# Splitting the background load of the last four input tiles across two steps of the SP queue

A Trainium2 kernel in raw Bass, reviewed for correctness before it was run.

## The reference

~~~python
import numpy as np
import jax
import jax.numpy as jnp
def _softmax(x, axis=-1):
    return jax.nn.softmax(x, axis=axis)
def _gelu(x):
    return jax.nn.gelu(x, approximate=True)
def _silu(x):
    return jax.nn.silu(x)
def _sigmoid(x):
    return jax.nn.sigmoid(x)
def _layernorm(x, axis=-1, eps=1e-05):
    m = jnp.mean(x, axis=axis, keepdims=True)
    v = jnp.var(x, axis=axis, keepdims=True)
    return (x - m) / jnp.sqrt(v + eps)
def _scatter_add(tgt, idx, src, axis=0):
    return tgt.at[idx].add(src)
def _segment_sum(src, seg, n):
    return jax.ops.segment_sum(src, seg, n)
kernel_name = 'mk_decoder_postln_d1_seqx_r8_3fd1f5'
def setup_inputs(seed: int=0):
    np.random.seed(seed)
    _w = jnp.asarray
    def _rec_inputs():
        import jax
        import jax.numpy as jnp
        _rk = jax.random.key(seed)
        x = 7.22e-05 + 1 * jax.random.normal(jax.random.fold_in(_rk, 1), (16, 128, 128), jnp.float32)
        _lenS = 128 - jax.random.randint(jax.random.fold_in(_rk, 7), (16,), 0, max(1, 128 // 4) + 1, jnp.int32)
        _lenS2 = 128 - jax.random.randint(jax.random.fold_in(_rk, 8), (16,), 0, max(1, 128 // 4) + 1, jnp.int32)
        _ctx_1024P = jax.random.normal(jax.random.fold_in(_rk, 11), (16, 16, 128), jnp.float32)
        _ctx_1024c = jax.random.dirichlet(jax.random.fold_in(_rk, 511), 0.3 * jnp.ones((16,), jnp.float32), (16, 128))
        _ctx_1024t = jnp.einsum('bsk,bkd->bsd', _ctx_1024c, _ctx_1024P)
        _ctx_1024t = _ctx_1024t * jax.lax.rsqrt(jnp.mean(jnp.square(_ctx_1024t)) + 1e-12) * 0.953939
        ctx_1024 = 4.13588e-05 + 0.999923 * (_ctx_1024t + 0.3 * jax.random.normal(jax.random.fold_in(_rk, 611), (16, 128, 128), jnp.float32))
        return (x, ctx_1024)
    x, ctx_1024 = _rec_inputs()
    def _L0_attn_setup():
        import jax, jax.numpy as jnp
        import numpy as np
        B, S, D = (2, 256, 128)
        H = 16
        HD = D // H
        SCALE = HD ** (-0.5)
        def _rope_tables(seq_len, dim, dtype=jnp.float32):
            inv_freq = 1.0 / 10000.0 ** (jnp.arange(0, dim, 2, dtype=jnp.float32) / dim)
            t = jnp.arange(seq_len, dtype=jnp.float32)
            freqs = t[:, None] * inv_freq[None, :]
            return (jnp.cos(freqs).astype(dtype), jnp.sin(freqs).astype(dtype))
        def _apply_rope(x, cos, sin):
            half = x.shape[-1] // 2
            x1, x2 = (x[..., :half], x[..., half:])
            c = cos[None, None, :, :]
            s = sin[None, None, :, :]
            rx1 = x1 * c - x2 * s
            rx2 = x1 * s + x2 * c
            return jnp.concatenate([rx1, rx2], axis=-1)
        key = jax.random.key(seed)
        k1, k2, k3 = jax.random.split(key, 3)
        x = jax.random.normal(k1, (B, S, D), dtype=jnp.float32)
        w_qkv = jax.random.normal(k2, (3 * D, D), dtype=jnp.float32) * D ** (-0.5)
        w_out = jax.random.normal(k3, (D, D), dtype=jnp.float32) * D ** (-0.5)
        b_out = jnp.zeros((D,), dtype=jnp.float32)
        return {'x': x, 'w_qkv': w_qkv, 'w_out': w_out, 'b_out': b_out}
    _L0_attn_all = _L0_attn_setup()
    _L0_attn_in = {k: v for k, v in _L0_attn_all.items() if k in ('w_qkv', 'w_out', 'b_out')}
    del _L0_attn_all
    def _L0_xattn_setup():
        import jax, jax.numpy as jnp
        import numpy as np
        D_MODEL = 128
        HEADS = 16
        D_HEAD = D_MODEL // HEADS
        SEQ = 256
        C = 2
        K_TOP = int(C * np.log(SEQ))
        key = jax.random.key(seed)
        ks = jax.random.split(key, 5)
        s = 0.02
        return {'Q': jax.random.normal(ks[0], (4, SEQ, D_MODEL), jnp.float32), 'K': jax.random.normal(ks[1], (4, SEQ, D_MODEL), jnp.float32), 'V': jax.random.normal(ks[2], (4, SEQ, D_MODEL), jnp.float32), 'Wq': jax.random.normal(ks[3], (D_MODEL, D_HEAD), jnp.float32) * s, 'bq': jnp.zeros((D_HEAD,), jnp.float32), 'Wout': jax.random.normal(ks[4], (HEADS * D_HEAD, D_MODEL), jnp.float32) * s, 'bout': jnp.zeros((D_MODEL,), jnp.float32)}
    _L0_xattn_all = _L0_xattn_setup()
    _L0_xattn_in = {k: v for k, v in _L0_xattn_all.items() if k in ('Wq', 'bq', 'Wout', 'bout')}
    del _L0_xattn_all
    def _L0_ffn_setup():
        import jax, jax.numpy as jnp
        import numpy as np
        D_MODEL = 128
        N_EXPERTS = 8
        TOP_K = 2
        LN_EPS = 1e-05
        key = jax.random.key(seed)
        ks = jax.random.split(key, 8)
        B, S, d, E = (2, 256, D_MODEL, N_EXPERTS)
        f = 2 * d
        s_in = 0.02
        return {'x': jax.random.normal(ks[0], (B, S, d), jnp.float32), 'Wg': jax.random.normal(ks[1], (d, E), jnp.float32) * s_in, 'bg': jnp.zeros((E,), jnp.float32), 'W1': jax.random.normal(ks[2], (E, d, f), jnp.float32) * s_in, 'b1': jnp.zeros((E, f), jnp.float32), 'W2': jax.random.normal(ks[3], (E, f, d), jnp.float32) * s_in, 'b2': jnp.zeros((E, d), jnp.float32), 'gamma': jnp.ones((d,), jnp.float32), 'beta': jnp.zeros((d,), jnp.float32)}
    _L0_ffn_all = _L0_ffn_setup()
    _L0_ffn_in = {k: v for k, v in _L0_ffn_all.items() if k in ('Wg', 'bg', 'W1', 'b1', 'W2', 'b2', 'gamma', 'beta')}
    del _L0_ffn_all
    return {'x': x, 'ctx_1024': ctx_1024, 'L0_attn_w_qkv': _L0_attn_in['w_qkv'], 'L0_attn_w_out': _L0_attn_in['w_out'], 'L0_attn_b_out': _L0_attn_in['b_out'], 'L0_xattn_Wq': _L0_xattn_in['Wq'], 'L0_xattn_bq': _L0_xattn_in['bq'], 'L0_xattn_Wout': _L0_xattn_in['Wout'], 'L0_xattn_bout': _L0_xattn_in['bout'], 'L0_ffn_Wg': _L0_ffn_in['Wg'], 'L0_ffn_bg': _L0_ffn_in['bg'], 'L0_ffn_W1': _L0_ffn_in['W1'], 'L0_ffn_b1': _L0_ffn_in['b1'], 'L0_ffn_W2': _L0_ffn_in['W2'], 'L0_ffn_b2': _L0_ffn_in['b2'], 'L0_ffn_gamma': _L0_ffn_in['gamma'], 'L0_ffn_beta': _L0_ffn_in['beta']}
def reference(x, ctx_1024, L0_attn_w_qkv, L0_attn_w_out, L0_attn_b_out, L0_xattn_Wq, L0_xattn_bq, L0_xattn_Wout, L0_xattn_bout, L0_ffn_Wg, L0_ffn_bg, L0_ffn_W1, L0_ffn_b1, L0_ffn_W2, L0_ffn_b2, L0_ffn_gamma, L0_ffn_beta):
    import jax
    import jax.numpy as jnp
    def _L0_attn_ref(x, w_qkv, w_out, b_out):
        import jax, jax.numpy as jnp
        import numpy as np
        B, S, D = (2, 256, 128)
        H = 16
        HD = D // H
        SCALE = HD ** (-0.5)
        def _rope_tables(seq_len, dim, dtype=jnp.float32):
            inv_freq = 1.0 / 10000.0 ** (jnp.arange(0, dim, 2, dtype=jnp.float32) / dim)
            t = jnp.arange(seq_len, dtype=jnp.float32)
            freqs = t[:, None] * inv_freq[None, :]
            return (jnp.cos(freqs).astype(dtype), jnp.sin(freqs).astype(dtype))
        def _apply_rope(x, cos, sin):
            half = x.shape[-1] // 2
            x1, x2 = (x[..., :half], x[..., half:])
            c = cos[None, None, :, :]
            s = sin[None, None, :, :]
            rx1 = x1 * c - x2 * s
            rx2 = x1 * s + x2 * c
            return jnp.concatenate([rx1, rx2], axis=-1)
        b, s, d = x.shape
        qkv = jnp.einsum('bsd,ed->bse', x, w_qkv)
        qkv = qkv.reshape(b, s, 3, H, HD).transpose(2, 0, 3, 1, 4)
        q, k, v = (qkv[0], qkv[1], qkv[2])
        cos, sin = _rope_tables(s, HD, x.dtype)
        q = _apply_rope(q, cos, sin)
        k = _apply_rope(k, cos, sin)
        scores = jnp.einsum('bhsd,bhtd->bhst', q, k) * SCALE
        attn = jax.nn.softmax(scores, axis=-1)
        out = jnp.einsum('bhst,bhtd->bhsd', attn, v)
        out = out.transpose(0, 2, 1, 3).reshape(b, s, d)
        return jnp.einsum('bsd,ed->bse', out, w_out) + b_out
    def _L0_xattn_ref(Q, K, V, Wq, bq, Wout, bout):
        import jax, jax.numpy as jnp
        import numpy as np
        D_MODEL = 128
        HEADS = 16
        D_HEAD = D_MODEL // HEADS
        SEQ = 256
        C = 2
        K_TOP = int(C * np.log(SEQ))
        B, L, _ = Q.shape
        q = (Q @ Wq + bq).transpose(0, 2, 1)
        k_ = (K @ Wq + bq).transpose(0, 2, 1)
        v = (V @ Wq + bq).transpose(0, 2, 1)
        Qf = jnp.fft.fft(q.astype(jnp.complex64))
        Kf = jnp.fft.fft(k_.astype(jnp.complex64))
        corr = jnp.real(jnp.fft.ifft(Qf * jnp.conj(Kf)))
        corr = corr.mean(axis=(0, 1))
        W_topk, I_topk = jax.lax.top_k(corr, K_TOP)
        W_topk = jax.nn.softmax(W_topk)
        def body(R, ws):
            w, shift = ws
            return (R + w * jnp.roll(v, -shift, axis=-1), None)
        R3, _ = jax.lax.scan(body, jnp.zeros_like(v), (W_topk, I_topk))
        R = jnp.broadcast_to(R3[:, None], (B, HEADS, D_HEAD, L)).reshape(B, L, HEADS * D_HEAD)
        return R @ Wout + bout
    def _L0_ffn_ref(x, Wg, bg, W1, b1, W2, b2, gamma, beta):
        import jax, jax.numpy as jnp
        import numpy as np
        D_MODEL = 128
        N_EXPERTS = 8
        TOP_K = 2
        LN_EPS = 1e-05
        logits = jnp.einsum('bsd,de->bse', x, Wg) + bg
        topk_vals, topk_idx = jax.lax.top_k(logits, TOP_K)
        topk_w = jax.nn.softmax(topk_vals, axis=-1)
        h = jax.nn.relu(jnp.einsum('bsd,edf->bsef', x, W1) + b1)
        eo = jnp.einsum('bsef,efd->bsed', h, W2) + b2
        sel = jnp.take_along_axis(eo, topk_idx[..., None], axis=2)
        mixed = jnp.sum(sel * topk_w[..., None], axis=2)
        y = mixed + x
        mu = jnp.mean(y, axis=-1, keepdims=True)
        var = jnp.mean(jnp.square(y - mu), axis=-1, keepdims=True)
        return gamma * (y - mu) * jax.lax.rsqrt(var + LN_EPS) + beta
    x = _layernorm(x + _L0_attn_ref(x, L0_attn_w_qkv, L0_attn_w_out, L0_attn_b_out), axis=-1)
    x = _layernorm(x + _L0_xattn_ref(x, ctx_1024, ctx_1024, L0_xattn_Wq, L0_xattn_bq, L0_xattn_Wout, L0_xattn_bout), axis=-1)
    x = _layernorm(x + _L0_ffn_ref(x, L0_ffn_Wg, L0_ffn_bg, L0_ffn_W1, L0_ffn_b1, L0_ffn_W2, L0_ffn_b2, L0_ffn_gamma, L0_ffn_beta), axis=-1)
    return x
_drawn_inputs = setup_inputs
def setup_inputs(seed=0):
    import zlib
    import numpy as np
    out = dict(_drawn_inputs(seed))
    spreads = {'L0_attn_b_out': (0.0, 0.1),
     'L0_xattn_bq': (0.0, 0.1),
     'L0_xattn_bout': (0.0, 0.1),
     'L0_ffn_bg': (0.0, 0.36),
     'L0_ffn_b1': (0.0, 0.8),
     'L0_ffn_b2': (0.0, 0.1),
     'L0_ffn_gamma': (1.0, 0.2),
     'L0_ffn_beta': (0.0, 0.1)}
    factors = {'L0_ffn_W1': 3.581, 'L0_ffn_W2': 2.78}
    for name, (base, spread) in spreads.items():
        noise = np.random.default_rng([zlib.crc32(name.encode()), seed]).standard_normal(out[name].shape)
        drawn = base * np.exp(spread * noise) if base else spread * noise
        out[name] = jnp.asarray(drawn.astype(out[name].dtype))
    for name, factor in factors.items():
        out[name] = (out[name] * factor).astype(out[name].dtype)
    return out
~~~

## The kernel before

This version passed the check below.

Parts that the change does not touch are left out, as marked.

~~~python
from contextlib import ExitStack
import concourse.bass as bass
import numpy as np
from concourse import mybir
ALU = mybir.AluOpType
ACT = mybir.ActivationFunctionType
AX_X = mybir.AxisListType.X
F32 = mybir.dt.float32
BF16 = mybir.dt.bfloat16
F32R = mybir.dt.float32r
U32 = mybir.dt.uint32
P = 128
B = 16
S = P
D = P
H, HD = 16, 8
SCALE = HD ** -0.5
QUAD = 4
WIDE = 32
SLOT = 64
PIECES = 6
MROW = PIECES * HD
K_AT = H * SLOT + 2 * HD
STACK = K_AT + H * SLOT
XC = 8
NF = S // 2 + 1
TOPK = int(2 * np.log(256))
E, FF = 8, 256
CH = FF // P
NCH = E * CH
G = 4
GT = B // G
EPS = 1e-5
SELECTED = -1.0e30
WARM_UP = 7
QKV = 3 * D + 2 * XC
DEEP = 4
Q_AHEAD = 13
HALF = GT // 2
LOADS = ((0, 1), (1, 4), (4, 8), (8, 12), (12, 16))
TURNED_Q = 3
ROPE_DVE = 2
def constant_tables():
    f32 = np.float32
    inv_freq = (f32(1.0) / f32(10000.0) ** (np.arange(0, HD, 2, dtype=f32) / f32(HD))).astype(f32)
    angle = np.arange(S, dtype=f32)[:, None] * inv_freq[None, :]
    cos, sin = np.cos(angle).astype(f32), np.sin(angle).astype(f32)
    turn = 2 * np.pi * np.outer(np.arange(S), np.arange(NF)) / S
    weight = np.where((np.arange(NF) == 0) | (np.arange(NF) == S // 2), 1.0, 2.0) / (S * B * XC)
    tables = {
        "rope_cos": np.concatenate([cos, cos], 1),
        "rope_sin": np.concatenate([-sin, sin], 1),
        "eps": np.full((P, GT), EPS),
        "minus_half": np.full((P, GT), -0.5),
        "expert_no": np.tile(np.arange(E), (P, GT)),
        "ident": np.eye(P),
        "dft": np.concatenate([np.cos(turn), np.sin(turn)], 1),
        "idft": np.concatenate([np.cos(turn.T), np.sin(turn.T)], 1),
        "idft_mean": np.concatenate([weight[:, None] * np.cos(turn.T), weight[:, None] * np.sin(turn.T)], 1),
    }
    out = {}
    for name, t in tables.items():
        full = np.zeros((P, t.shape[1]), f32)
        full[: t.shape[0]] = t
        out[name] = full
    return out
def table_columns():
    at, cols = 0, {}
    for name, t in constant_tables().items():
        cols[name] = (at, at + t.shape[1])
        at += t.shape[1]
    return cols, at
def wait(eng, sem, value):
    if isinstance(value, int) and value <= 0:
        return
    eng.wait_ge(sem, value)
def build_program(nc, a, out):
    with ExitStack() as ctx:
        def sb(name, shape, dt=F32):
            return ctx.enter_context(nc.sbuf_tensor(name, shape, dt))
        def sem(name):
            return ctx.enter_context(nc.semaphore(name))
        score_pair = ctx.enter_context(nc.psum_tensor("score_pair", [P, 1024], F32))
        scoreT_pair = ctx.enter_context(nc.psum_tensor("scoreT_pair", [P, 1024], F32))
        bank = [score_pair[:, 0:512], score_pair[:, 512:1024], scoreT_pair[:, 0:512], scoreT_pair[:, 512:1024]]
        bank += [ctx.enter_context(nc.psum_tensor(f"bank{i}", [P, 512], F32)) for i in range(4, 8)]
        qkv_bank, turn_bank, pv_bank, out_bank = bank[4:8]
        later_bank = [bank[i] for i in (0, 1, 0, 1, 2, 3, 0, 1, 2, 3, 0, 1, 2, 3, 0, 1)]
        def hidden_bank(g, c):
            return later_bank[c] if g else bank[c % 4]
        first_x2T_bank = (pv_bank, qkv_bank)
        first_cross_bank = (turn_bank, bank[0])
        ASIDE = (13, 15)
        def sum_bank(n):
            return qkv_bank if n in ASIDE else pv_bank
        def same_bank_before(n):
            return max([i for i in range(n) if (i in ASIDE) == (n in ASIDE)], default=-1)
        expert_bank = bank[4:6] + bank[2:4]
        cols, n_cols = table_columns()
        table = sb("table", [P, n_cols])
        def tab(name, p=P):
            return table[0:p, cols[name][0]:cols[name][1]]
        ident = tab("ident")
        ident16 = sb("ident16", [P, P], BF16)
        head_ones = sb("head_ones", [P, QUAD * WIDE])
        wqkv = sb("wqkv", [P, 3 * D + XC])
        wo = sb("wo", [P, D + XC])
        xwq = sb("xwq", [P, XC])
        xwo = sb("xwo", [P, D])
        bias = sb("bias", [P, 4, D])
        B_OUT, GAMMA, BETA, CROSS_OUT = range(4)
        bq_row = sb("bq_row", [1, XC])
        constant_row = sb("constant_row", [1, NF])
        small_b = sb("small_b", [P, 2 * XC])
        xbq = small_b[:, XC:2 * XC]
        mean_w = sb("mean_w", [P, P])
        turned_w = sb("turned_w", [P, 2, P])
        gate_b = sb("gate_b", [P, E])
        gate_w = sb("gate_w", [P, E])
        w1 = sb("w1", [P, E * FF])
        w1_part = sb("w1_part", [P, 2, E * FF], F32R)
        b1 = sb("b1", [P, NCH])
        w2 = sb("w2", [P, NCH, D])
        b2d = sb("b2d", [3 * GT * E, GT, D])
        b2_part = sb("b2_part", [3 * GT * E, GT, D], F32R)
        gate_w_part = sb("gate_w_part", [P, 2, E], F32R)
        early = sb("early", [P, NCH * GT * P])
        hT = early[:, :].rearrange("p (c n) -> p c n", c=NCH)
        xT, cT = (early[:, i * B * S:(i + 1) * B * S].rearrange("p (n s) -> p n s", n=B) for i in range(2))
        prob = [early[:, i * B * S:(i + 1) * B * S].rearrange("p (i j s) -> p i j s", i=QUAD, j=QUAD) for i in range(2, 4)]
        x_ext = sb("x_ext", [P, B, D + 2 * XC])
        rot = sb("rot", [P, 2, 2 * D])
        qk = sb("qk", [P, 2 * D])
        rest = sb("rest", [P, 2 * D])
        stack = [sb(f"stack{i}", [P, STACK], BF16) for i in range(2)]
        kT_all = sb("kT_all", [P, DEEP, H // 2, S], BF16)
        qT_all = sb("qT_all", [P, DEEP, H // 2, S], BF16)
        kT, qT = ([t[:, i, :, :] for i in range(DEEP)] for t in (kT_all, qT_all))
        x_kept = qT_all[:, :, :, :].rearrange("p g c s -> p (g c s)").bitcast(F32).rearrange("p (g n d) -> p g n d", g=G, n=GT)
        rowmax = sb("rowmax", [P, H])
        mstack = sb("mstack", [P, P], BF16)
        mT = [sb(f"mT{i}", [P, S], BF16) for i in range(2)]
        qkv_all = sb("qkv_all", [P, B, QKV])
        v_pad = [sb(f"v_pad{i}", [P, QUAD, QUAD, WIDE]) for i in range(2)]
        rden = sb("rden", [P, S])
        attnT = sb("attnT", [P, S])
        y1 = [sb(f"y1{i}", [P, D + XC]) for i in range(DEEP)]
        st1 = [sb(f"st1{i}", [P, 6]) for i in range(2)]
        mv1 = [sb(f"mv1{i}", [P, 2]) for i in range(DEEP)]
        ve1 = sb("ve1", [P, 1])
        rs1 = [sb(f"rs1{i}", [P, 1]) for i in range(DEEP)]
        x1_all = sb("x1_all", [P, B, D + XC])
        kf = sb("kf", [NF, 2, 2, P])
        prod = sb("prod", [NF, 2, 2 * P])
        reim = sb("reim", [NF, 2])
        part = sb("part", [NF, 2, P])
        lag = sb("lag", [NF, 2, P])
        left = sb("left", [P, 2, S])
        best = sb("best", [P, 16])
        nmax = sb("nmax", [P, 1])
        expc = sb("expc", [P, S])
        expk = sb("expk", [P, TOPK])
        ksum = sb("ksum", [P, 1])
        krec = sb("krec", [P, 1])
        wsel = sb("wsel", [P, S])
        mix = sb("mix", [P, D])
        vx = early[:, 0:B * D].rearrange("p (g n h c) -> p g n h c", g=G, n=GT, h=H)
        y2 = sb("y2", [P, GT, D])
        st2 = sb("st2", [P, GT, 6])
        mv2 = sb("mv2", [P, GT, 2])
        ve2 = sb("ve2", [P, GT])
        sd = sb("sd", [P, 5])
        warm = sb("warm", [P, 6])
        z_sums = sb("z_sums", [P, 2, GT - 1])
        rs2 = sb("rs2", [P, GT])
        x2 = sb("x2", [P, GT, D])
        x2b = sb("x2b", [P, G, GT * D])
        x2T_part = sb("x2T_part", [P, 2, GT * P], F32R)
        logit = sb("logit", [P, GT, E])
        top = sb("top", [P, GT, E])
        idx = sb("idx", [P, GT, E], U32)
        idxf = sb("idxf", [P, GT, 2])
        gap = sb("gap", [P, GT])
        egap = sb("egap", [P, GT])
        den = sb("den", [P, GT])
        gw = sb("gw", [P, 2, GT])
        hot = sb("hot", [P, 2, GT, E])
        hotw = sb("hotw", [P, 2, GT, E])
        gate = sb("gate", [P, G, GT * E])
        gate_part = sb("gate_part", [P, 3, GT * E], F32R)
        gateT = sb("gateT", [3 * GT * E, P], F32R)
        acc = x_ext[:, :, 0:D].rearrange("p (g n) d -> p g n d", g=G)
        x1b = x1_all[:, :, 0:D].rearrange("p (g n) d -> p g n d", g=G)
        vk_all = x_ext[:, :, D + XC:D + 2 * XC]
        odd_sum = sb("odd_sum", [P, 2, D])
        st3 = sb("st3", [P, GT, 6])
        mv3 = sb("mv3", [P, GT, 2])
        ve3 = sb("ve3", [P, GT])
        rs3 = sb("rs3", [P, GT])
        yn = sb("yn", [P, GT, D])
        z = sb("z", [P, GT, D])
        st4 = sb("st4", [P, GT, 6])
        mv4 = sb("mv4", [P, GT, 2])
        ve4 = sb("ve4", [P, GT])
        rs4 = sb("rs4", [P, GT])
        res = bass.AP(qkv_all, 0, [[B * QKV, P], [GT * D, G], [D, GT], [1, D]])
        names = """attn_w cross_w cross_b small_tables first_ident late_tables proj_w bout_in rows_ready w1_in w2_in late_w b2_blocks ident_cast apart cleared ones_ready q_tr q_T v_cleared b2_clear
            mean_ready col_mean flat_w turned turned_kept folded fold_w fold_b
            qkv qkv_kept rope_prod qk_rot hi rest_ready mid mid_copy lo k_tr k_T score maxed max_rows m_tr m_T
            scoreT prob_ready pv v_padded rden_ready attn_T proj xb_ready xe_ready y1_sum y1_stats y1_aggr ve1_ready rs1_ready
            x1_ready x1b_ready
            k_freq kf_ready q_freq spec_sum spec_part lag_ready corr_ready topk
            expc_ready expk_ready krec_ready circ_ready mix_ready mix_kept
            vx_ready x_out x_kept y2_sum first_sums y2_stats y2_aggr ve2_ready rs2_ready x2_ready x2b_ready x2_tr x2T_high x2T_low w1_high w1_low
            logit_ready route gap_ready egap_ready gate_ready gate_tr gateT_ready b2_mixed acc_ready
            hidden hT_ready experts summed added gate_split last_yn last_z last_res b2_high b2_low gate_w_high gate_w_low stored
            y3_stats y3_aggr ve3_ready rs3_ready yn_ready z_ready z_stats z_aggr ve4_ready rs4_ready
            res_ready nmax_ready z_mean z_square last_sd1 last_rs1 first_sd2 first_rs2 second_res third_res last_sd last_rs first_x_out""".split()
        s = {n: sem(n) for n in names}
        s_x = [sem(f"x_in{i}") for i in range(len(LOADS))]
        s_xn = [sem(f"x_rows{i}") for i in range(G)]
        s_qT = [sem(f"qT_in{i}") for i in range(DEEP)]
        s_m = [sem(f"m_in{i}") for i in range(DEEP)]
        def live(n):
            return 0 <= n < B
        def landed(n):
            return n // DEEP + 1
        def q_landed(n):
            return sum(i % DEEP == n % DEEP for i in range(TURNED_Q, n + 1))
        n_proj_w, n_late, n_stack_clear = 2, 6, 4
        n_small = cols["expert_no"][1]
        n_first = cols["ident"][1]
        def w1_quarter(i):
            return slice(i * NCH * D // 4, (i + 1) * NCH * D // 4)
        def apart(dve):
            dve.sem_inc(s["apart"], 1)
        LOGITS_AT, GAP_AT, GATE_AT, MIX_AT, NEXT_MIX_AT = 2, 4, 9, 12, 2
        ALL = slice(0, GT)
        block = ctx.enter_context(nc.Block())
        def load(eng, i):
            first, end = LOADS[i]
            for dst, src in ((xT, a["xT"]), (cT, a["ctxT"])):
                eng.dma_start(dst[:, first:end, :], src[first:end].rearrange("n d s -> d n s")).then_inc(s_x[i], 16)
        @block.sync
        def _(sp):
            load(sp, 0)
            load(sp, 1)
            sp.dma_start(wo[:, 0:D], a["woT"]).then_inc(s["proj_w"], 16)
            sp.dma_start(bias[:, B_OUT, :], a["b_out"].partition_broadcast(P)).then_inc(s["proj_w"], 16)
            load(sp, 2)
            def x_rows(g):
                sp.dma_start(x_ext[:, g * GT:(g + 1) * GT, 0:D], a["x"][g * GT:(g + 1) * GT].rearrange("b s d -> s b d")).then_inc(s_xn[g], 16)
            for g in range(G):
                x_rows(g)
            load(sp, 3)
            def w1_part_in(i):
                e = slice(i * (E // QUAD), (i + 1) * (E // QUAD))
                sp.dma_start(w1[:, w1_quarter(i)].rearrange("d (e f) -> d e f", f=FF), a["w1"][e].rearrange("e d f -> d e f")).then_inc(s["w1_in"], 16)
            def w2_part_in(i):
                e = slice(i * (E // QUAD), (i + 1) * (E // QUAD))
                sp.dma_start(w2[:, i * (NCH // QUAD):(i + 1) * (NCH // QUAD), :], a["w2"][e].rearrange("e (c p) d -> p (e c) d", p=P)).then_inc(s["w2_in"], 16)
            def late_rows(dst, src):
                sp.dma_start(dst, src).then_inc(s["late_w"], 16)
            late = ((xwo[:, :], a["xwo"]), (gate_w[:, :], a["gate_w"]), (b1[:, :], a["b1"]),
                    (bias[:, GAMMA, :], a["gamma"].partition_broadcast(P)), (bias[:, BETA, :], a["beta"].partition_broadcast(P)),
                    (gate_b[:, :], a["bg"].partition_broadcast(P)))
            def background_load(n):
                if n == 4:
                    load(sp, 4)
                elif n == 5:
                    sp.dma_start(table[:, n_first:], a["tables"][:, n_first:]).then_inc(s["late_tables"], 16)
                    sp.dma_start(bias[:, CROSS_OUT, :], a["bout"].partition_broadcast(P)).then_inc(s["bout_in"], 16)
                    sp.dma_start(bq_row[:, :], a["bq"].unsqueeze(0)).then_inc(s["late_tables"], 16)
                elif n in (6, 7, 8, 9):
                    w1_part_in(n - 6)
                elif n == 15:
                    for i in range(QUAD):
                        w2_part_in(i)
            def b2_block(n):
                sp.wait_ge(s["b2_clear"], 1)
                for i in range(3):
                    at = i * GT * E + n * E
                    sp.dma_start(b2d[at:at + E, n, :], a["b2"]).then_inc(s["b2_blocks"], 16)
            for n in range(GT):
                b2_block(n)
            for dst, src in late:
                late_rows(dst, src)
            def q_transpose(n):
                wait(sp, s["scoreT"], 2 * (n - DEEP + 1))
                sp.wait_ge(s["mid_copy"], n + 1)
                sp.wait_ge(s["lo"], n + 1)
                sp.dma_start_transpose(out=qT[n % DEEP][:, :, :], in_=stack[n % 2][:, 0:H * SLOT]).then_inc(s_qT[n % DEEP], 16)
            def spread_maxima(n):
                sp.wait_ge(s["m_T"], n + 1)
                for at in (MROW, SLOT + MROW):
                    rows = slice(at, at + H)
                    sp.dma_start(qT[n % DEEP][rows, :, :], mT[n % 2][rows, :].unsqueeze(1).broadcast_to([H, H // 2, S]))\
                        .then_inc(s_m[n % DEEP], 16)
            spread_maxima(0)
            background_load(0)
            q_transpose(3)
            spread_maxima(1)
            background_load(1)
            spread_maxima(2)
            q_transpose(4)
            background_load(2)
            q_transpose(5)
            spread_maxima(3)
            background_load(3)
            q_transpose(6)
            spread_maxima(4)
            background_load(4)
            q_transpose(7)
            spread_maxima(5)
            background_load(5)
            q_transpose(8)
            spread_maxima(6)
            background_load(6)
            q_transpose(9)
            spread_maxima(7)
            background_load(7)
            q_transpose(10)
            spread_maxima(8)
            background_load(8)
            q_transpose(11)
            spread_maxima(9)
            background_load(9)
            q_transpose(12)
            spread_maxima(10)
            background_load(10)
            q_transpose(13)
            spread_maxima(11)
            background_load(11)
            q_transpose(14)
            spread_maxima(12)
            background_load(12)
            q_transpose(15)
            spread_maxima(13)
            background_load(13)
            spread_maxima(14)
            background_load(14)
            spread_maxima(15)
            background_load(15)
            def store(g, tiles):
                if g == G - 1 and tiles.start == GT - 1:
                    sp.wait_ge(s["last_res"], 1)
                elif g == G - 1 and tiles.start == 1:
                    sp.wait_ge(s["second_res"], 1)
                else:
                    sp.wait_ge(s["res_ready"], GT * g + tiles.stop)
                sp.dma_start(out[g * GT + tiles.start:g * GT + tiles.stop].rearrange("n s d -> s n d"), res[:, g, tiles, :])\
                    .then_inc(s["stored"], 16)
            for g in range(G - 1):
                store(g, ALL)
            for n in (0, 1, GT - 1):
                store(G - 1, slice(n, n + 1))
            sp.wait_ge(s["stored"], 16 * (G - 1 + GT))
        def piece(n, q_row, k_row):
            return bass.AP(stack[n % 2], q_row, [[STACK, P], [K_AT + k_row - q_row, 2], [SLOT, H], [1, HD]])
        def heads(ap):
            return ap.rearrange("p (a h d) -> p a h d", a=2, d=HD)
        maxima_slot = out_bank[:, 2 * D:2 * D + S // 2].bitcast(BF16)
        turned_slots = turn_bank[:, :].bitcast(BF16).rearrange("p (c s) -> p c s", c=H // 2)
        q_turned_slots = pv_bank[:, :].bitcast(BF16).rearrange("p (c s) -> p c s", c=H // 2)
        def maxima_columns(row):
            return bass.AP(mstack, MROW + row, [[P, P], [2, 2], [SLOT, 2], [QUAD, QUAD]])
        def rope_products(eng, n):
            eng.wait_ge(s["qkv_kept"], n + 1)
            wait(eng, s["qk_rot"], n)
            cosines = tab("rope_cos").unsqueeze(1).broadcast_to([P, 2 * H, HD])
            eng.tensor_tensor(rot[:, 0, :].rearrange("p (h d) -> p h d", d=HD), qkv_all[:, n, 0:2 * D].rearrange("p (h d) -> p h d", d=HD),
                              cosines, ALU.mult).then_inc(s["rope_prod"], 1)
            pairs = qkv_all[:, n, 0:2 * D].rearrange("p (h a d) -> p h a d", a=2, d=HD // 2)
            turned = rot[:, 1, :].rearrange("p (h a d) -> p h a d", a=2, d=HD // 2)
            for a in range(2):
                sines = tab("rope_sin")[:, a * (HD // 2):(a + 1) * (HD // 2)].unsqueeze(1).broadcast_to([P, 2 * H, HD // 2])
                eng.tensor_tensor(turned[:, :, a, :], pairs[:, :, 1 - a, :], sines, ALU.mult).then_inc(s["rope_prod"], 1)
        def rope_sum(eng, n):
            eng.wait_ge(s["rope_prod"], 3 * n + 3)
            wait(eng, s["hi"], n)
            wait(eng, s["rest_ready"], n)
            eng.tensor_tensor(qk[:, :], rot[:, 0, :], rot[:, 1, :], ALU.add).then_inc(s["qk_rot"], 1)
        def remainder(eng, n):
            eng.wait_ge(s["hi"], n + 1)
            wait(eng, s["lo"], n)
            wait(eng, s["mid_copy"], n)
            eng.tensor_tensor(heads(rest[:, :]), heads(qk[:, :]), piece(n, 2 * HD, 0), ALU.subtract)\
                .then_inc(s["rest_ready"], 1)
        def third_piece(eng, n):
            eng.wait_ge(s["rest_ready"], n + 1)
            eng.wait_ge(s["mid"], n + 1)
            eng.tensor_tensor(piece(n, HD, 4 * HD), heads(rest[:, :]), piece(n, 0, 3 * HD),
                               ALU.subtract).then_inc(s["lo"], 1)
        def pieces_of_maxima(eng, n):
            eng.wait_ge(s["maxed"], 2 * (n + 1))
            wait(eng, s["m_tr"], n)
            rows = rowmax[:, :].rearrange("p (u a j) -> p u a j", u=2, a=2)
            eng.tensor_copy(maxima_columns(0), rows).then_inc(s["max_rows"], 1)
            eng.wait_ge(s["max_rows"], 2 * n + 1)
            eng.tensor_tensor(maxima_columns(1), rows, maxima_columns(0), ALU.subtract).then_inc(s["max_rows"], 1)
        def normal_rows(eng, n):
            eng.wait_ge(s["rs1_ready"], n + 1)
            eng.tensor_scalar(x1_all[:, n, :], y1[n % DEEP][:, :], mv1[n % DEEP][:, 0:1], rs1[n % DEEP][:, :],
                              ALU.subtract, ALU.mult).then_inc(s["x1_ready"], 1)
        @block.gpsimd
        def _(pool):
            for i in range(2):
                pool.memset(bass.AP(stack[i], MROW, [[STACK, P], [SLOT, H], [1, SLOT - MROW]]), 0.0).then_inc(s["cleared"], 1)
                pool.memset(bass.AP(stack[i], K_AT + MROW, [[STACK, P], [SLOT, H], [1, SLOT - MROW]]), 0.0).then_inc(s["cleared"], 1)
            pool.wait_ge(s["cleared"], n_stack_clear)
            for i in range(2):
                own = bass.AP(stack[i], K_AT + MROW, [[STACK, P], [2 * SLOT + 2, H // 2], [SLOT, 2], [1, 2]])
                pool.memset(own, -1.0).then_inc(s["cleared"], 1)
            for i in range(2):
                pool.memset(v_pad[i][:, :, :, :], 0.0).then_inc(s["v_cleared"], 1)
            pool.memset(head_ones[:, :], 0.0).then_inc(s["ones_ready"], 1)
            pool.wait_ge(s["ones_ready"], 1)
            pool.memset(bass.AP(head_ones, 0, [[QUAD * WIDE, P], [WIDE + HD, QUAD], [1, HD]]), 1.0).then_inc(s["ones_ready"], 1)
            pool.memset(b2d[:, :, :], 0.0).then_inc(s["b2_clear"], 1)
            def inverse_deviation(n):
                pool.wait_ge(s["y1_aggr"], n + 1)
                wait(pool, s["rs1_ready"], n)
                pool.tensor_tensor(ve1[:, :], mv1[n % DEEP][:, 1:2], tab("eps")[:, 0:1], ALU.add).then_inc(s["ve1_ready"], 1)
                pool.wait_ge(s["ve1_ready"], n + 1)
                wait(pool, s["x1_ready"], n - DEEP + 1)
                pool.tensor_tensor(rs1[n % DEEP][:, :], ve1[:, :], tab("minus_half")[:, 0:1], ALU.pow)\
                    .then_inc(s["rs1_ready"], 1)
            def pad_v(n):
                if n == 0:
                    pool.wait_ge(s["v_cleared"], 2)
                pool.wait_ge(s["qkv_kept"], n + 1)
                wait(pool, s["pv"], n - 1)
                dst = bass.AP(v_pad[n % 2], 0,
                              [[QUAD * QUAD * WIDE, P], [QUAD * WIDE, QUAD], [WIDE + HD, QUAD], [1, HD]])
                pool.tensor_copy(dst, qkv_all[:, n, 2 * D:3 * D].rearrange("p (j i d) -> p j i d", j=QUAD, i=QUAD))\
                    .then_inc(s["v_padded"], 1)
            def small_columns(n):
                if n == 0:
                    pool.wait_ge(s["fold_b"], 1)
                    pool.wait_ge(s["cross_b"], 16)
                pool.wait_ge(s["qkv_kept"], n + 1)
                pool.tensor_tensor(x_ext[:, n, D:D + 2 * XC], qkv_all[:, n, 3 * D:QKV], small_b[:, :], ALU.add)\
                    .then_inc(s["xe_ready"], 1)
            pool.wait_ge(s["small_tables"], 16)
            def w1_low_piece(i):
                pool.wait_ge(s["w1_high"], i + 1)
                pool.tensor_tensor(w1_part[:, 1, w1_quarter(i)], w1[:, w1_quarter(i)], w1_part[:, 0, w1_quarter(i)].bitcast(F32), ALU.subtract)\
                    .then_inc(s["w1_low"], 1)
            def expand_v(g):
                if g == 0:
                    pool.wait_ge(s["xe_ready"], B)
                src = vk_all.rearrange("p (g n) c -> p g n c", g=G)[:, g, :, :].unsqueeze(2).broadcast_to([P, GT, H, XC])
                pool.tensor_copy(vx[:, g, :, :, :], src).then_inc(s["vx_ready"], 1)
            pad_v(0)
            rope_products(pool, 2)
            rope_sum(pool, 2)
            rope_products(pool, 3)
            remainder(pool, 2)
            rope_sum(pool, 3)
            pad_v(1)
            third_piece(pool, 2)
            remainder(pool, 3)
            rope_products(pool, 4)
            rope_sum(pool, 4)
            third_piece(pool, 3)
            remainder(pool, 4)
            rope_products(pool, 5)
            third_piece(pool, 4)
            rope_sum(pool, 5)
# ... lines 470 to 598 left out
        def _(act):
# ... lines 600 to 610 left out
            def first_piece(n):
# ... lines 612 to 617 left out
                elif n >= 2:
                    act.wait_ge(s_qT[(n - 2) % DEEP], 16 * q_landed(n - 2))
                dst = bass.AP(stack[n % 2], 2 * HD, [[STACK, P], [SLOT, 2 * H], [HD, 3], [1, HD]])
                src = qk[:, :].rearrange("p (h d) -> p h d", d=HD).unsqueeze(2).broadcast_to([P, 2 * H, 3, HD])
                act.activation(dst, src, ACT.Copy).then_inc(s["hi"], 1)
            def second_piece(n):
                act.wait_ge(s["rest_ready"], n + 1)
# ... lines 625 to 758 left out
            def gateT_copy(g):
                act.wait_ge(s["gate_tr"], g + 1)
                act.activation(gateT[:, :], out_bank[0:3 * GT * E, 0:P], ACT.Copy).then_inc(s["gateT_ready"], 1)
            def hidden(g, first, end):
                for c in range(first, end):
                    act.wait_ge(s["hidden"], NCH * g + c + 1)
                    act.activation(hT[:, c, :], hidden_bank(g, c)[:, :], ACT.Relu, bias=b1[:, c:c + 1])\
# ... lines 766 to 813 left out
        def _(pe):
# ... lines 815 to 824 left out
            def qkv(n):
                for i, (first, end) in enumerate(LOADS):
                    if n == first:
                        pe.wait_ge(s_x[i], 32)
                wait(pe, s["qkv_kept"], n)
                if n == 0:
                    pe.matmul(qkv_bank[:, 0:3 * D], xT[:, n, :], wqkv[:, 0:3 * D], start=True, stop=True)
                    pe.wait_ge(s["cross_w"], 16)
                    pe.matmul(bank[2][:, 0:XC], mean_w[:, :], xwq[:, :], start=True, stop=True).then_inc(s["col_mean"], 1)
                    pe.wait_ge(s["flat_w"], 1)
                    pe.matmul(qkv_bank[:, 3 * D:3 * D + XC], xT[:, n, :], wqkv[:, 3 * D:3 * D + XC], start=True, stop=True)
                else:
                    pe.matmul(qkv_bank[:, 0:3 * D + XC], xT[:, n, :], wqkv[:, :], start=True, stop=True)
                pe.matmul(qkv_bank[:, 3 * D + XC:QKV], cT[:, n, :], xwq[:, :], start=True, stop=True).then_inc(s["qkv"], 1)
            def scores(n, u):
                if u == 0:
# ... lines 841 to 853 left out
            def scoresT(n, u):
# ... lines 855 to 866 left out
                mm.then_inc(s["scoreT"], 1)
            def transposes(n, at, dst, done):
                for c in range(H // 2):
                    mm = pe.transpose(dst[:, c, :], stack[n % 2][:, at + 2 * c * SLOT:at + 2 * (c + 1) * SLOT], ident16[:, :])
                mm.then_inc(done, 1)
            def k_transposes(n):
# ... lines 873 to 932 left out
            dft = tab("dft")
            def spectrum(dst, src, done):
                pe.matmul(dst[0:NF, 0:P], dft[:, 0:NF], src, start=True, stop=True)
                pe.matmul(dst[0:NF, P:2 * P], dft[:, NF:2 * NF], src, start=True, stop=True).then_inc(s[done], 1)
            def key_spectrum():
                pe.wait_ge(s["xe_ready"], B)
                pe.wait_ge(s["late_tables"], 32)
                pe.wait_ge(s["attn_T"], B - 1)
                spectrum(pv_bank, vk_all, "k_freq")
            def query_columns(first, end):
                return x1_all[:, first:end, D:D + XC]
            def start_query_spectrum():
                wait(pe, s["k_T"], B)
# ... lines 946 to 1098 left out
            def logits(g):
# ... lines 1100 to 1103 left out
                for n in range(GT):
                    dst = out_bank[:, 2 * n * E:2 * (n + 1) * E]
                    pe.matmul(dst, x2T_part[:, 0, n * P:(n + 1) * P], gate_w_part[:, :, :].rearrange("p k e -> p (k e)"),
                              start=True, stop=False, skip_group_check=True)
                    mm = pe.matmul(dst[:, 0:E], x2T_part[:, 1, n * P:(n + 1) * P], gate_w_part[:, 0, :],
                                   start=False, stop=True, skip_group_check=True)
                mm.then_inc(s["logit_ready"], 1)
# ... lines 1111 to 1113 left out
            def b2_mix(g):
                pe.wait_ge(s["gateT_ready"], g + 1)
                pe.matmul(out_bank[:, :], gateT[:, :], b2_part[:, :, :].rearrange("p n d -> p (n d)"),
                          start=True, stop=True).then_inc(s["b2_mixed"], 1)
            def hidden(g, first, end):
                if first == 0:
                    pe.wait_ge(s["x2T_high"], g + 2)
                for c in range(first, end):
                    if c >= 6 or (g == 0 and c >= 4):
                        pe.wait_ge(s["hT_ready"], NCH * g + c - 3)
# ... lines 1124 to 1208 left out
        def _(dve):
# ... lines 1210 to 1406 left out
            dve.tensor_scalar(mix[:, :], out_bank[:, 0:D], krec[:, :], None, ALU.mult).then_inc(s["mix_kept"], 1)
            def statistics(src, st, stats, mv, aggr, g):
                for n in range(GT):
                    dve.bn_stats(st[:, n, :], src(n)).then_inc(s[stats], 1)
                for n in range(GT):
                    dve.wait_ge(s[stats], GT * g + n + 1)
                    apart(dve)
                    dve.bn_aggr(mv[:, n, :], st[:, n, :]).then_inc(s[aggr], 1)
            def normalise(dst, src, mv, rs, done):
                for n in range(GT):
                    dve.tensor_scalar(dst(n), src(n), mv[:, n, 0:1], rs[:, n:n + 1], ALU.subtract, ALU.mult)\
                        .then_inc(s[done], 1)
            def pre_sums(g):
# ... lines 1420 to 1459 left out
            ROUTE = 18
# ... lines 1461 to 1628 left out
def kernel(x, ctx_1024, L0_attn_w_qkv, L0_attn_w_out, L0_attn_b_out, L0_xattn_Wq, L0_xattn_bq, L0_xattn_Wout,
# ... lines 1630 to 1633 left out
    arrays = {
        "x": x, "xT": x.transpose(0, 2, 1), "ctxT": ctx_1024.transpose(0, 2, 1),
        "wqkvT": L0_attn_w_qkv.T, "woT": L0_attn_w_out.T, "b_out": L0_attn_b_out,
        "xwq": L0_xattn_Wq, "bq": L0_xattn_bq, "xwo": L0_xattn_Wout, "bout": L0_xattn_bout,
# ... lines 1638 to 1643 left out
    a = {name: nc.dram_tensor(f"in_{name}", v.shape, mybir.dt.from_np(v.dtype), kind="ExternalInput").ap()
         for name, v in arrays.items()}
    out = nc.dram_tensor("out", (B, S, D), F32, kind="ExternalOutput").ap()
# ... lines 1647 to 1650 left out
~~~

## The change

The last group of `LOADS`, tiles 12 to 15, was fetched by two back-to-back DMAs on the SP queue at one background step. The change separates them. The transposed input goes out at step 3 and the transposed context at step 4, so that less bulk traffic stands in front of the latency-sensitive query transposes and maxima spreads. A helper `load_one` issues one of the two transfers, and `load` keeps its old meaning by calling it twice.

~~~diff
--- before.py
+++ after.py
@@ -236,12 +236,15 @@
             dve.sem_inc(s["apart"], 1)
         LOGITS_AT, GAP_AT, GATE_AT, MIX_AT, NEXT_MIX_AT = 2, 4, 9, 12, 2
         ALL = slice(0, GT)
         block = ctx.enter_context(nc.Block())
+        def load_one(eng, i, which):
+            first, end = LOADS[i]
+            dst, src = ((xT, a["xT"]), (cT, a["ctxT"]))[which]
+            eng.dma_start(dst[:, first:end, :], src[first:end].rearrange("n d s -> d n s")).then_inc(s_x[i], 16)
         def load(eng, i):
-            first, end = LOADS[i]
-            for dst, src in ((xT, a["xT"]), (cT, a["ctxT"])):
-                eng.dma_start(dst[:, first:end, :], src[first:end].rearrange("n d s -> d n s")).then_inc(s_x[i], 16)
+            for which in range(2):
+                load_one(eng, i, which)
         @block.sync
         def _(sp):
             load(sp, 0)
             load(sp, 1)
@@ -264,10 +267,10 @@
             late = ((xwo[:, :], a["xwo"]), (gate_w[:, :], a["gate_w"]), (b1[:, :], a["b1"]),
                     (bias[:, GAMMA, :], a["gamma"].partition_broadcast(P)), (bias[:, BETA, :], a["beta"].partition_broadcast(P)),
                     (gate_b[:, :], a["bg"].partition_broadcast(P)))
             def background_load(n):
-                if n == 4:
-                    load(sp, 4)
+                if n in (3, 4):
+                    load_one(sp, len(LOADS) - 1, n - 3)
                 elif n == 5:
                     sp.dma_start(table[:, n_first:], a["tables"][:, n_first:]).then_inc(s["late_tables"], 16)
                     sp.dma_start(bias[:, CROSS_OUT, :], a["bout"].partition_broadcast(P)).then_inc(s["bout_in"], 16)
                     sp.dma_start(bq_row[:, :], a["bq"].unsqueeze(0)).then_inc(s["late_tables"], 16)
~~~

## The check

The check is the build for the chip, then a run in the instruction-level simulator with its race detector on. The run must end, and the outputs must be finite and agree with the reference within bounds. The ways it can end:

A. it passes
B. a data race: two accesses to the same memory (SBUF, PSUM or DRAM) that nothing orders, a PSUM bank conflict among them
C. a semaphore race: a wait that different increments can meet, or an increment or clear that is not ordered with a wait and can change what the wait sees
D. deadlock or hang: instructions wait on each other for ever, whether the build finds the cycle, the simulator stops, or the run times out
E. NaN or inf turns up in an output or on the way
F. wrong values: finite, but they differ from the reference by more than the check allows
G. a read of memory that was never written or still holds another tile's data, or an access out of bounds
H. the build refuses the kernel: no space, an operand or instruction that the hardware rules do not allow, or a check of the builder such as low-precision accumulation
I. the chip stops the program with an error

## The review, before the run

**What the code now issues.** `LOADS` has five entries, so `len(LOADS) - 1` is 4 and the group is (12, 16). At n = 3, `load_one(sp, 4, 0)` moves `a["xT"][12:16]` into `xT[:, 12:16, :]`. At n = 4, `load_one(sp, 4, 1)` moves `a["ctxT"][12:16]` into `cT[:, 12:16, :]`. Step 3 was empty before and the `elif` arms begin at 5, so no other background load is displaced. Each of the two transfers is issued exactly once. `load` for groups 0 to 3 still issues x and then the context, as before.

**Semaphore `s_x[4]`.** It receives 16 from each DMA, 32 in all. The reader shown is `pe.wait_ge(s_x[i], 32)` in `qkv(12)`. A wait for 32 needs both complete increments, because either transfer alone gives at most 16. Partial increments from different DMA engines therefore cannot meet the wait early, and the order in which the two transfers finish does not matter. No third increment reaches this semaphore. Other DMAs now stand between the pair on the queue, but `late_tables` already has that form: `table` and `bq_row` with the `bout` load between them, and one wait for 32.

**Deadlock.** The sequence is `spread_maxima(3)`, `background_load(3)`, `q_transpose(6)`, `spread_maxima(4)`, `background_load(4)`. The x transfer now needs `m_T` at 4 rather than 5. The context transfer is issued behind the same SP waits as before. `load_one` adds no wait, so SP has no new blocking point. `qkv(12)` depends on nothing later than it did in the passing version.

**Overwrite of live data.** This is the only hazard that an earlier write could create. `early` has 16·4·128 = 8192 columns per partition.
- `xT` is columns 0 to 2047, and its tiles 12 to 15 are columns 1536 to 2047.
- `cT` is columns 2048 to 4095.
- The two `prob` buffers are columns 4096 to 8191, so softmax results in flight at step 3 are disjoint from the new write.
- `vx` covers columns 0 to 2047, but its first writer waits for `xe_ready` at B. That comes after every `qkv`, and so after the wait for 32.
- `hT` covers all of `early`, but it belongs to the later expert phase.

No visible code reads or writes columns 1536 to 2047 before tile 12. Groups 0 to 3 write other tiles of `xT`.

**Neighbours on the SP queue.** `q_transpose(6)` now follows a plain load of 128 × 4 × 512 bytes, 256 KiB. The Trainium skill's page "DMA: Bandwidth & Descriptors" says that a transpose next to ordinary DMAs needs no serialisation. The waits of `q_transpose` on `scoreT`, `mid_copy` and `lo` are unchanged, as is the wait of `spread_maxima` on `m_T`. Their consumers wait on `s_qT` and `s_m`, not on queue position, so a shift in time cannot reorder them.

**Shapes, dtype, build.** The slice and the `n d s -> d n s` rearrange are the same expressions as before, with F32 on both sides. The inner run is 128 contiguous floats, or 512 bytes. The tuple index `which` takes only 0 and 1. No allocation, semaphore or instruction form is new.

**Numerics.** The same bytes land in the same places before the same matmuls read them, so the values are unchanged.

**Least trusted place.** The omitted PE and ACT setup could use the tail of `xT` as scratch, for instance for the warm-up. Such a use would belong to the start of the program. The x load still sits behind `m_T` at 4, which comes after four tiles of scores and maxima. Groups 1 to 3 write their parts of the same buffer far earlier with no guard at all. That suspicion has little left to stand on.

Chances: A 95%, B 1.5%, C 1%, D 1%, E 0.2%, F 0.5%, G 0.4%, H 0.3%, I 0.1%.

Forecast: A

## The result

The version passed the check. It also gave the right result on a Trainium2 chip.

## Which parts matter

Each of these was run through the same check:

- the change without its part at lines 268 to 269 (from `if n == 4:`) of the kernel before: passed the check

## Why

**What changed in the instruction stream.** `LOADS` has five groups, so `len(LOADS) - 1` is 4 and the group is (12, 16). Background step 3 issued nothing before. It now issues `load_one(sp, len(LOADS) - 1, n - 3)` with `which` 0, the transposed x. Step 4 issues the same call with `which` 1, the transposed context. Both transfers use the expressions of the old `load`, with the same destinations and the same semaphore.

**The semaphore count.** `s_x[4]` gets 16 from each transfer and no other increment, so its final value is 32. The wait `pe.wait_ge(s_x[i], 32)`, reached when `n == first`, asks for exactly that total. No mixture of partial increments can reach 32 before both transfers are complete. It therefore does not matter that other DMAs now stand between the two, or which of them finishes first.

A wait for 16 would have been wrong. The skill page "DMA: Bandwidth & Descriptors" says that engine completions of one DMA can fill the count meant for another on a shared semaphore. Calling `load` at both steps would also have been wrong: 64 increments could arrive, 32 of them could be a mixture, and the second copies could land while PE reads the tiles. Neither slip was run.

**Progress.** `load_one` contains no wait, so SP gains no place to block. The context transfer stays at step 4, where the passing version had both. The x transfer moves earlier, behind `spread_maxima(3)`, whose wait is `m_T` at 4 instead of 5. On SP, nothing now stands behind a wait that it did not stand behind before.

Two slips here would have hung.
- Losing one transfer leaves `s_x[4]` at 16, and PE waits at `qkv(12)` for ever.
- Moving one transfer to step 12 places it after `spread_maxima(12)`, which waits for `m_T` at 13. That value counts tile 12's maxima, and those need `qkv(12)`, which waits for the transfer.

Neither was run, and lines that produce `m_T` are left out.

**The memory written earlier.** Only the x transfer moves, so only columns 1536 to 2047 of `early` are written sooner.
- `cT` holds columns 2048 to 4095, and the two `prob` buffers hold 4096 to 8191.
- `vx` overlaps the x tiles, but `expand_v(0)` first waits for `xe_ready` at `B`. That count follows `qkv_kept` for every tile, and so follows the reads of `xT`.

Had `xT` shared columns with `prob`, the earlier DMA could have raced with tiles then in flight.

**What the runs settle.** The full change passed the check and gave the right result on a chip. With the edit of the two `background_load` lines taken out, the refactoring of `load` alone also passed, which shows that the helper is neutral in itself. The evidence does not settle whether the move makes the kernel faster, since no timing is shown. The runs also do not tell how much later either transfer could have gone; by the printed order, step 10 already stands behind `q_transpose(12)`, whose wait for `lo` at 13 needs tile 12.

## On a chip

A simulator pass leaves open how the two transfers and the DMAs between them finish on real engines; the DMA skill page says that completion is not in queue order, and the wait for the full 32 in `qkv` covers every order. The same page allows a transpose next to ordinary DMAs, as in `q_transpose(6)` after the x load. The version was also right on a Trainium2 chip in the run reported.

## The review in hindsight

The forecast of A was right. The deciding step was the count on `s_x[4]`: "A wait for 32 needs both complete increments, because either transfer alone gives at most 16." That closed the semaphore suspicion whatever stands between the pair on the queue.

The second deciding step was to see that only one of the two transfers moves, and that it moves earlier. This reduced the deadlock question to "`load_one` adds no wait" and the race question to columns 1536 to 2047 of `early`. The review then computed the column ranges of `cT`, `prob` and `vx` instead of trusting the buffer names.

Its least trusted place, a use of the tail of `xT` as scratch in omitted lines, was stated as a doubt and given little weight. The passing run with the race detector on agrees with that. No real flaw shows in the steps.

## What to carry to other kernels

When two DMAs that share one semaphore and can be in flight together are moved apart in a queue, check that every reader waits for the sum of all their increments and of any earlier ones, and that no other increment in flight can be mixed into that count. For the transfer that moves earlier, compute the column range of its destination and look for other views of the same buffer still in use. For one that moves later, check that no wait in front of it depends on the data it brings.
